# A change to a kernel

A Trainium2 kernel in raw Bass. Each change is traced through the code before it is run; then its result is given, and at the end why.

## The inputs

The reference program's inputs, by name, type and shape:

~~~text
x: float32 [8, 256, 512]
ctx_2048: float32 [8, 256, 512]
g_xattn: float32 [1]
g_ffn: float32 [1]
L0_xattn_Wq: float32 [256, 256]
L0_xattn_bq: float32 [256]
L0_xattn_Wk: float32 [256, 256]
L0_xattn_bk: float32 [256]
L0_xattn_Wv: float32 [256, 256]
L0_xattn_bv: float32 [256]
L0_xattn_Wo: float32 [256, 256]
L0_xattn_bo: float32 [256]
L0_ffn_gate_w: float32 [12, 512]
L0_ffn_w1: float32 [12, 320, 512]
L0_ffn_w2: float32 [12, 512, 320]
L0_ffn_w3: float32 [12, 320, 512]
~~~

## The kernel

This version passes the check below. Parts that the changes do not touch are left out, as marked.

~~~python
from contextlib import ExitStack
import concourse.bass as bass
from concourse import mybir
ALU = mybir.AluOpType
ACT = mybir.ActivationFunctionType
AX_X = mybir.AxisListType.X
F32 = mybir.dt.float32
F16 = mybir.dt.float16
I32 = mybir.dt.int32
U32 = mybir.dt.uint32
U16 = mybir.dt.uint16
P = 128
EPS = 1e-5
class At:
    def __init__(self, i, mul, add):
        self.i, self.mul, self.add = i, mul, add
    def value(self, k=1, c=0):
        if self.i is None:
            return k * self.add + c
        return self.i * (k * self.mul) + (k * self.add + c)
    def before(self, n):
        return At(self.i, self.mul, self.add - n)
def wait(eng, sem, at, k, c=0, alone=None):
    if at.i is None and k * at.add + c <= 0:
        return
    assert k * at.add + c > 0, "a wait against nothing in a loop's first round"
    value = at.value(k, c)
    if alone is not None and at.i is not None:
        value = eng.to_reg(value)
        eng.wait_ge(alone, 1)
    eng.wait_ge(sem, value)
class Signals:
    def __init__(self, sem):
# ... lines 34 to 53 left out
        self.on = sem("on")
# ... lines 55 to 66 left out
def flamingo_kernel(nc, x, ctx_in, g_xattn, g_ffn, WqT, bq, WkT, bk, WvT, bv, WoT, bo, gateT, wall, out):
    B, C, T = x.shape
    H, DK = 16, C // 16
    CT, TT = C // P, T // P
    NE = gateT.shape[1]
    WCOL = wall.shape[2]
    FT = 3
    F = (WCOL - FT * T) // (2 * TT)
    assert -(-F // P) == FT
    FL = F - (FT - 1) * P
    TOP = 2
    TOK = B * C
    NT = TOK // P
    TILES = (TOP * TOK + NE * (P - 1)) // P
    SCALE = DK ** -0.5
    ZW = H * T // P
    G = H // 2
    SHIFT = 64.0
    PARTS = 3
    GROUPS, GH = H // 4, 4
    RING = 4
    UM = H * TT // 2
    Z_LEAST, Z_MOST = 1e-20, 1e30
    HOT = TOP * NT // 4
    LO = 2048.0
    TR = 4
    EB = 4
    HB = 2 * (FT - 1) + 1
    assert 2 * FL == P
    W2 = TT * 2 * F
    WS, HS = 256.0, 16.0
    WQ = WCOL // 4
    q_dram = nc.dram_tensor("q_parts", [2, C, T], F16).ap()
    k_dram = nc.dram_tensor("k_parts", [2, C, T], F16).ap()
    z_dram = nc.dram_tensor("inverse_sums", [GH, GROUPS, T], F32).ap()
    shift_dram = nc.dram_tensor("shift_rows", [H, T], F16).ap()
    xn_dram = nc.dram_tensor("tokens_normed", [TOK, 2 * T], F16).ap()
    w_dram = nc.dram_tensor("weight_parts", [NE, P, 2, WCOL], F16).ap()
# ... lines 105 to 108 left out
    with top:
        def sb(name, shape, dt=F32, stack=top):
            return stack.enter_context(nc.sbuf_tensor(name, shape, dt))
        def sem(name):
            return top.enter_context(nc.semaphore(name))
        res = sb("residual", [P, NT * T])
        ident = sb("ident", [P, P])
        ident16 = sb("ident16", [P, P], F16)
        ones = sb("ones", [P, P])
        below = sb("below", [P, P])
        gate = sb("gate", [P, TT, NE])
        lgT = sb("lgT", [NE, C])
        logits = sb("logits", [P, NT * NE])
        rows = sb("rows", [1, 2 * C + 2])
        cols = sb("cols", [P, 4 * CT + 5])
        ok = sb("ok", [P, ZW])
        ok_min = sb("ok_min", [P, 1])
        bad = sb("bad", [P, 1], U16)
        maxima = sb("maxima", [P, H * TT])
        shift_t = sb("shift_t", [H * TT, P], F16)
        neg_half = sb("neg_half", [P, CT])
        top8 = sb("top8", [P, NT, 8])
        idx8 = sb("idx8", [P, NT, 8], U32)
        iota_i = sb("iota_i", [P, P], I32)
        iota_f = sb("iota_f", [P, P])
        tok_i = sb("tok_i", [P, TOP * NT], I32)
        tok_f = sb("tok_f", [P, TOP * NT])
        keep_et = sb("keep_et", [P, NE * NT])
        att = ExitStack()
        Q = [sb(f"Q{i}", [P, G, T], F16, att) for i in range(2)]
        K = [sb(f"K{i}", [P, G, T], F16, att) for i in range(2)]
        V = [sb(f"V{i}", [P, TT, H, 2 * DK], F32, att) for i in range(2)]
# ... lines 141 to 144 left out
        kf = sb("kf", [P, CT, T], F32, att)
        qs = sb("qs", [P, 2, CT, T], F16, att)
        ks = sb("ks", [P, 2, CT, T], F16, att)
        osum = [sb(f"osum{i}", [P, GROUPS, T], F32, att) for i in range(2)]
        ocz = sb("ocz", [P, 2, CT, T], F32, att)
        oc, zc = ocz[:, 0], ocz[:, 1]
        w4 = ocz[:, :, :, :].rearrange("p a b t -> p (a b t)").rearrange("p (n k c) -> p n k c", n=4, k=CT)
        zl = sb("zl", [P, ZW], F32, att)
        zr = sb("zr", [P, ZW], F32, att)
        on = kf
        xn2 = sb("xn2", [P, CT, T], F32, att)
        xs2 = sb("xs2", [P, 2, CT, T], F16, att)
        wf = [sb(f"wf{i}", [P, WQ], F32, att) for i in range(2)]
        wp = [sb(f"wp{i}", [P, 2, WQ], F16, att) for i in range(2)]
        xT2 = sb("xT2", [P, CT, T], F32, att)
        w4s = sb("w4s", [P, 2, 4, CT, C], F16, att)
        cs = sb("cs", [P, 2, CT, T], F16, att)
        xs = sb("xs", [P, 2, CT, T], F16, att)
        os_ = sb("os", [P, 2, CT, T], F16, att)
        bv_all = sb("bv_all", [P, C], F32, att)
        stats = sb("stats", [P, CT, 6], F32, att)
        mv = sb("mv", [P, CT, 2], F32, att)
        veps = sb("veps", [P, CT], F32, att)
# ... lines 168 to 173 left out
        W = sb("W", [P, EB * 2 * WCOL], F16)
# ... lines 175 to 219 left out
        hh = [sb(f"hh{i}", [P, F]) for i in range(2)]
        hs = [sb(f"hs{i}", [P, 2 * F], F16) for i in range(2)]
        hT = [sb(f"hT{i}", [P, HB, P], F16) for i in range(2)]
        yo = [sb(f"yo{i}", [P, T]) for i in range(TR)]
        S = [top.enter_context(nc.psum_tensor(f"S{i}", [P, 2 * T], F32)) for i in range(2)]
        O = [top.enter_context(nc.psum_tensor(f"O{i}", [P, T], F32)) for i in range(2)]
        MA = top.enter_context(nc.psum_tensor("MA", [P, T], F32))
        MC = top.enter_context(nc.psum_tensor("MC", [P, T], F32))
        h1_ps, h3_ps = S[0][:, 0:F], S[0][:, T:T + F]
        xt_ps, ht_ps = S[1][:, 0:T].bitcast(F16), S[1][:, T:2 * T].bitcast(F16)
        y_ps = O[0]
        bq_c, bk_c, bo_c = (cols[:, n * CT:(n + 1) * CT] for n in range(3))
        bog_c = cols[:, 3 * CT:4 * CT]
        tg_c = cols[:, 4 * CT:4 * CT + 2]
        tgs_c = cols[:, 4 * CT + 4:4 * CT + 5]
        bv_r = rows[:, 0:C]
        g_r = rows[:, 2 * C:2 * C + 2]
        fast = Signals(lambda name: sem("f_" + name))
        slow = Signals(lambda name: sem("g_" + name))
        s_okall = sem("s_okall")
        s_oksum = sem("s_oksum")
        s_bad = sem("s_bad")
        s_rows = [sem(f"s_rows{i}") for i in range(2)]
        s_done = sem("s_done")
        def both_runs(eng, attention):
            attention(eng, fast, False)
            eng.wait_ge(s_bad, 1)
            with eng.If(eng.value_load(bad[0:1, 0:1], min_val=0, max_val=1) > 0):
                attention(eng, slow, True)
# ... lines 249 to 252 left out
        s_pool_c = sem("s_pool_c")
        s_num = sem("s_num")
        s_best = sem("s_best")
        s_hot = sem("s_hot")
# ... lines 257 to 259 left out
        s_bias = sem("s_bias")
        s_tanh = sem("s_tanh")
        s_bog = sem("s_bog")
        s_vone = sem("s_vone")
        A_USES = {n: k for k, n in enumerate(("k0", "k1", "q0", "q1", "v0", "v1"))}
        C_USES = {n: k for k, n in enumerate(("o0", "o1", "t0", "t1", "lg", "lt"))}
        NA, NCU = len(A_USES), len(C_USES)
        EXTRA = {3: "k0", 4: "k1", 5: "q0", 7: "q1", 8: "o0", 9: "v0", 10: "o1", 11: "v1", 12: "t0", 13: "t1",
                 14: "lg", 15: "lt"}
        ON_AT, XN2_AT = 6, 11
        OZ = 16 * 4 * GH
        VS = GROUPS * TT
        def quarters(t):
            if t.i is None and t.add == 0:
                steps, experts = (4, 6, 8, 11), (0,)
            elif t.i is None and t.add == 1:
                steps, experts = (0, 2, 4, 6, 8, 10, 12, 14), (1, 2)
            elif t.i is None and t.add == B:
                steps, experts = (0, 2, 4, 6, 8, 10, 12, 13), (NE - 3, NE - 2)
            elif t.i is None and t.add == B + 1:
                steps, experts = (7, 7, 9, 9), (NE - 1,)
            else:
                steps, experts = (0, 5, 9, 12), (t.before(-1),)
            experts = [e if isinstance(e, At) else At(None, 0, e) for e in experts]
            return [(v, experts[n // 4], n % 4) for n, v in enumerate(steps)]
        def slots(eng, slot):
            slot(eng, At(None, 0, 0), 0, True, False, False)
            slot(eng, At(None, 0, 1), 1, True, True, False)
            with eng.Fori(0, (B - 2) // 2) as i:
                slot(eng, At(i, 2, 2), 0, True, True, True)
                slot(eng, At(i, 2, 3), 1, True, True, True)
            slot(eng, At(None, 0, B), 0, False, True, True)
            slot(eng, At(None, 0, B + 1), 1, False, False, True)
        s_r = sem("s_r")
        s_wexp = sem("s_wexp")
# ... lines 295 to 300 left out
        s_wf = [sem(f"s_wf{i}") for i in range(2)]
        s_whi, s_wlo = sem("s_whi"), sem("s_wlo")
        s_wst = [sem(f"s_wst{i}") for i in range(2)]
# ... lines 304 to 316 left out
        def tiles(eng, step):
            first = TR - 1
            rounds = (TILES - first - 1) // TR
            for n in range(first):
                step(eng, At(None, 0, n), n)
            with eng.Fori(0, rounds) as i:
                for n in range(first, first + TR):
                    step(eng, At(i, TR, n), n)
            for n in range(first + rounds * TR, TILES):
                step(eng, At(None, 0, n), n)
# ... lines 327 to 332 left out
        def _(sp):
            sp.dma_start(w4[:, 0, :, :], WkT.rearrange("(k p) n -> p k n", p=P)).then_inc(s_const, 16)
            def attention(sp, g, guard):
                sp.sem_inc(g.oz, 16)
                sp.sem_inc(g.xnst, 16)
                def load_batch(b, par):
                    sp.dma_start(ctx_sb[par][:, :, :],
                                 c_v[bass.ds(b.value(), 1)].rearrange("b p m t -> p (b m) t")).then_inc(g.xc, 16)
                    sp.dma_start(res[:, bass.ds(b.value(CT * T), CT * T)].rearrange("p (m t) -> p m t", m=CT),
                                 x_v[bass.ds(b.value(), 1)].rearrange("b p m t -> p (b m) t")).then_inc(g.xc, 16)
                def slot(sp, t, par, a, b_, c):
                    if b_ and guard:
                        bb = t.before(1)
                        wait(sp, g.shld, bb, 32, 0, s_bog)
                        wait(sp, g.shift, bb, 1, 1, s_bog)
                        sp.dma_start(shift_dram.rearrange("h (n p) -> (h n) p", p=P), shift_t[:, :])\
                            .then_inc(g.shst, 16)
                        wait(sp, g.shst, bb, 16, 16, s_bog)
                        for s in range(2):
                            row = 64 * s + PARTS * DK
                            sp.dma_start(Q[1 - par][row:row + 1, :, :],
                                         shift_dram.rearrange("(a g s) t -> s a g t", s=2, a=1)[s]).then_inc(g.shld, 16)
                    if a:
                        wait(sp, g.xc, t, 32, 0, s_bog)
                        wait(sp, g.a_free, t, NA, -NA)
                        load_batch(t, par)
                    if c:
                        bc = t.before(2)
                        wait(sp, g.os, bc, GROUPS, GROUPS, s_bog)
                        wait(sp, g.on, bc, 1, 1)
                        sp.dma_start(zl[:, :], osum[par][DK::2 * DK, :, :]).then_inc(g.zl, 16)
                        for half in range(2):
                            for j in range(GH):
                                if (half, j) == (1, 0):
                                    wait(sp, g.rz, bc, 1, 1)
                                    sp.dma_start(z_dram.rearrange("j g t -> (j g t)").rearrange("(p n) -> p n", p=P),
                                                 zr[:, :]).then_inc(g.zst, 16)
                                dst0 = 64 * half + DK * j
                                src = osum[par][2 * DK * j:2 * DK * j + DK, half::2, :]
                                sp.dma_start(oc[dst0:dst0 + DK, :, :], src).then_inc(g.oz, 16)
                        wait(sp, g.zst, bc, 16, 16)
                        for half in range(2):
                            for j in range(GH):
                                dst0 = 64 * half + DK * j
                                src = z_dram[j:j + 1, half::2, :].to_broadcast([DK, CT, T])
                                sp.dma_start(zc[dst0:dst0 + DK, :, :], src).then_inc(g.oz, 16)
                    if a:
                        wait(sp, g.qk, t, 16 * 4 * PARTS, 0, s_bog)
                        wait(sp, g.kl, t, 1, 1)
                        sp.dma_start(k_dram.rearrange("h (m p) t -> p h m t", p=P), ks[:, :, :, :]).then_inc(g.qkst, 16)
                        wait(sp, g.ql, t, 1, 1)
                        sp.dma_start(q_dram.rearrange("h (m p) t -> p h m t", p=P), qs[:, :, :, :]).then_inc(g.qkst, 16)
                        wait(sp, g.qkst, t, 32, 32, s_bog)
                        wait(sp, g.full, t, 2 * VS, -2 * VS)
                        sp.wait_ge(s_rows[par], 4)
                        for s in range(2):
                            for r, (qp, kp) in enumerate(((0, 0), (1, 0), (0, 1))):
                                for stack, dram, part in ((Q, q_dram, qp), (K, k_dram, kp)):
                                    src = dram[part].rearrange("(g s c) t -> s c g t", s=2, c=DK)[s]
                                    sp.dma_start(stack[par][64 * s + DK * r:64 * s + DK * (r + 1), :, :], src)\
                                        .then_inc(g.qk, 16)
                    if c:
                        bc = t.before(2)
                        wait(sp, g.c_free, bc, NCU, C_USES["o1"] + 2, s_bog)
                        sp.dma_start(out_v[bass.ds(bc.value(), 1)].rearrange("b p m t -> p (b m) t"),
                                     res[:, bass.ds(bc.value(CT * T), CT * T)].rearrange("p (m t) -> p m t", m=CT))\
                            .then_inc(g.outst, 16)
                        wait(sp, g.x2l, bc, 1, 1, s_bog)
                        dst = xn_dram[bass.ds(bc.value(C), C)].rearrange("(m p) (h t) -> p h m t", p=P, h=2)
                        sp.dma_start(dst, xs2[:, :, :, :]).then_inc(g.xnst, 16)
                slots(sp, slot)
                sp.wait_ge(g.xnst, 16 * B + 16)
                sp.wait_ge(g.outst, 16 * B)
            both_runs(sp, attention)
            sp.sem_inc(s_stored, 1)
            sp.wait_ge(s_pool_c, 5)
            for n in range(TT):
                sp.dma_start(out[TOK:TOK + P, n * P:(n + 1) * P], ones[:, :]).then_inc(s_spare, 16)
            for n in range(2):
                sp.wait_ge(s_wst[n], 16 * 2 * NE)
            for e in range(EB // 2, NE):
                if e == EB:
                    sp.wait_ge(s_table, 1)
                if e >= EB:
                    end = sp.value_load(table[0:1, 2 * TILES + e - EB:2 * TILES + e - EB + 1], min_val=1,
                                        max_val=TILES + 1)
                    sp.wait_ge(s_y, end)
                sp.wait_ge(s_wr, 16 * e)
                sp.dma_start(W[:, (e % EB) * 2 * WCOL:(e % EB + 1) * 2 * WCOL],
                             w_dram[e].rearrange("p h n -> p (h n)")).then_inc(s_wr, 16)
            sp.wait_ge(s_wr, 16 * NE)
        @block.gpsimd
        def _(pool):
            pool.memset(ident[:, :], 0.0).then_inc(s_pool_c, 1)
            pool.memset(ones[:, :], 1.0).then_inc(s_pool_c, 1)
            pool.memset(neg_half[:, :], -0.5).then_inc(s_pool_c, 1)
            pool.wait_ge(s_pool_c, 3)
            pool.affine_select(out=ident[:, :], in_=ident[:, :], compare_op=ALU.not_equal, fill=1.0, base=0,
                               pattern=[[-1, P]], channel_multiplier=1).then_inc(s_pool_c, 1)
            pool.affine_select(out=below[:, :], in_=ones[:, :], compare_op=ALU.is_gt, fill=0.0, base=0,
                               pattern=[[1, P]], channel_multiplier=-1).then_inc(s_pool_c, 1)
            pool.wait_ge(s_pool_c, 5)
            pool.tensor_copy(ident16[:, :], ident[:, :]).then_inc(s_vone, 1)
            for i in range(2):
                pool.memset(V[i][:, :, :, DK:2 * DK], 1.0).then_inc(s_vone, 1)
            pool.iota(iota_i[:, :], pattern=[[1, P]], base=0, channel_multiplier=0).then_inc(s_num, 1)
            pool.iota(tok_i[:, :], pattern=[[0, TOP], [P, NT]], base=0, channel_multiplier=1).then_inc(s_num, 1)
            pool.memset(keep_et[:, :], 1.0).then_inc(s_num, 1)
            pool.wait_ge(s_num, 3)
            pool.tensor_copy(iota_f[:, :], iota_i[:, :]).then_inc(s_num, 1)
            pool.tensor_copy(tok_f[:, :], tok_i[:, :]).then_inc(s_num, 1)
            pool.memset(keep_et[:, ::NT], 0.0).then_inc(s_num, 1)
            def attention(pool, g, guard):
                def lo_part(b, parts, f, hi, lo):
                    wait(pool, hi, b, 1, 1)
                    pool.tensor_tensor(parts[:, 1], f[:, :, :], parts[:, 0], ALU.subtract).then_inc(lo, 1)
                def slot(pool, t, par, a, b_, c):
                    if a:
                        pool.wait_ge(s_pool_c, 5)
                        lo_part(t, cs, ctx_sb[par], g.ch, g.cl)
                        wait(pool, g.mv, t, CT, CT, s_pool_c)
                        pool.tensor_scalar(veps[:, :], mv[:, :, 1], EPS, None, ALU.add).then_inc(g.veps, 1)
                        wait(pool, g.veps, t, 1, 1)
                        pool.tensor_tensor(rstd[:, :], veps[:, :], neg_half[:, :], ALU.pow).then_inc(g.rstd, 1)
                        lo_part(t, xs, xn, g.xh, g.xl)
                        lo_part(t, ks, kf, g.kh, g.kl)
                    if c:
                        lo_part(t.before(2), os_, on, g.oh, g.ol)
                    if a:
                        lo_part(t, qs, qf, g.qh, g.ql)
                    if c:
                        bc = t.before(2)
                        wait(pool, g.mv2, bc, CT, CT, s_pool_c)
                        pool.tensor_scalar(veps2[:, :], mv2[:, :, 1], EPS, None, ALU.add).then_inc(g.veps2, 1)
                        wait(pool, g.veps2, bc, 1, 1)
                        pool.tensor_tensor(rstd2[:, :], veps2[:, :], neg_half[:, :], ALU.pow).then_inc(g.rstd2, 1)
                        wait(pool, g.x2h, bc, 1, 1)
                        pool.tensor_tensor(xs2[:, 1], xn2[:, :, :], xs2[:, 0], ALU.subtract).then_inc(g.x2l, 1)
                slots(pool, slot)
            both_runs(pool, attention)
# ... lines 473 to 478 left out
            def gather(j):
                if j >= TR:
                    pool.wait_ge(s_xt, j - TR + 1)
                pool.indirect_dma_start(out=xg[j % TR][:, :], out_offset=None, in_=xn_dram[:, :],
                                        in_offset=bass.IndirectOffsetOnAxis(ap=slot_tok[:, j:j + 1], axis=0))\
                    .then_inc(s_xg[j % TR], 16)
# ... lines 485 to 489 left out
            for j in range(TILES):
# ... lines 491 to 493 left out
                pool.indirect_dma_start(out=out[:, :],
                                        out_offset=bass.IndirectOffsetOnAxis(ap=slot_out[:, j:j + 1], axis=0),
                                        in_=yo[j % TR][:, :], in_offset=None, compute_op=ALU.add)\
                    .then_inc(s_add, 16)
# ... lines 498 to 501 left out
        def _(act):
            act.dma_start(bv_r, bv.rearrange("(a n) -> a n", a=1)).then_inc(s_rowc, 16)
            for n, g_ in enumerate((g_xattn, g_ffn)):
                act.dma_start(g_r[:, n:n + 1], g_.rearrange("(a n) -> a n", a=1)).then_inc(s_rowc, 16)
            for dst, src in ((bq_c, bq), (bk_c, bk), (bo_c, bo)):
                act.dma_start(dst, src).then_inc(s_const2, 16)
            for n, src in enumerate((WqT, WvT, WoT)):
                act.dma_start(w4[:, n + 1, :, :], src.rearrange("(k p) n -> p k n", p=P)).then_inc(s_const2, 16)
            act.dma_start(gate[:, :, :], gateT.rearrange("(k p) n -> p k n", p=P)).then_inc(s_const2, 16)
            act.wait_ge(s_bias, 2)
            act.activation(tg_c, cols[:, 4 * CT + 2:4 * CT + 4], ACT.Tanh).then_inc(s_tanh, 1)
            def shift_rows():
                for r0 in (64 * s + 32 for s in range(2)):
                    one = ones[r0:r0 + 32, 0:1].to_broadcast([32, G * T])
                    for stack, factor in ((Q, 0.0), (K, SHIFT)):
                        act.activation(stack[0][r0:r0 + 32, :, :].rearrange("p g t -> p (g t)"), one, ACT.Copy,
                                       scale=factor).then_inc(s_rows[0], 1)
            def attention(act, g, guard):
                def load_quarter(e, c):
                    act.dma_start(wf[c % 2][:, :], wall[bass.ds(e.value(), 1), :, c * WQ:(c + 1) * WQ]
                                  .rearrange("e p n -> p (e n)")).then_inc(s_wf[c % 2], 16)
                def store_quarter(e, c):
                    wait(act, s_wlo, e, 4, c + 1, s_bias)
                    act.dma_start(w_dram[bass.ds(e.value(), 1), :, :, c * WQ:(c + 1) * WQ]
                                  .rearrange("e p h n -> p (e h) n"), wp[c % 2][:, :, :]).then_inc(s_wst[c % 2], 16)
                    e, c = (e, c + 2) if c < 2 else (e.before(-1), c - 2)
                    if e.i is not None or e.add < NE:
                        load_quarter(e, c)
                if not guard:
                    act.wait_ge(g.xc, 32)
                    for n in range(2):
                        load_quarter(At(None, 0, 0), n)
                    shift_rows()
                def slot(act, t, par, a, b_, c):
                    splits = [] if guard else quarters(t)
                    if not b_:
                        for _, e, c in splits:
                            store_quarter(e, c)
                        return
                    b = t.before(1)
                    for u in range(2 * VS):
                        wait(act, g.full, b, 2 * VS, u + 1)
                        wait(act, g.pv, b, VS, u // 2 - RING // 2 + 1)
                        act.activation(prob[:, u % RING, :], S[u % 2][:, :], ACT.Exp, scale=SCALE).then_inc(g.exp, 1)
                        for v, e, c in splits:
                            if u == 2 * min(v + 2, VS - 1) + 1:
                                store_quarter(e, c)
                slots(act, slot)
                act.wait_ge(g.pv, B * VS)
                act.wait_ge(g.oz, OZ * B + 16)
            both_runs(act, attention)
            for n in range(2):
                act.wait_ge(s_wst[n], 16 * 2 * (NE - 1))
            for e in range(EB // 2):
                if e >= 1:
# ... lines 557 to 561 left out
            def gate_tile(act, j, n):
                wait(act, s_h1, j, 1, 1)
                if n >= 2:
                    wait(act, s_hh, j, 1, -1)
                act.activation(act1[n % 2][:, :], h1_ps, ACT.Silu, scale=1.0 / WS).then_inc(s_silu, 1)
            def hi_part(act, j, n):
                wait(act, s_hh, j, 1, 1)
                if n >= 2:
                    wait(act, s_ht, j, 1, -1)
                act.activation(hs[n % 2][:, 0:F], hh[n % 2][:, :], ACT.Copy).then_inc(s_hi, 1)
            def weigh(act, j, n):
                wait(act, s_y, j, 1, 2)
                if n >= TR:
                    wait(act, s_add, j, 16, 16 - 16 * TR)
                act.activation(yo[n % TR][:, :], y_ps[:, :], ACT.Copy, scale=slot_w[:, bass.ds(j.value(), 1)])\
                    .then_inc(s_yo, 1)
            def step(act, j, n):
                gate_tile(act, j, n)
                hi_part(act, j, n)
                if n >= 1:
                    weigh(act, j.before(1), n - 1)
            act.wait_ge(s_tok, 3)
            tiles(act, step)
            weigh(act, At(None, 0, TILES - 1), TILES - 1)
        @block.vector
        def _(dve):
            def split_projections(ns):
                for n in ns:
                    dve.tensor_scalar(w4s[:, 0, n], w4[:, n], WS, None, ALU.mult).then_inc(s_w4, 1)
                    dve.wait_ge(s_w4, 2 * n + 1)
                    dve.scalar_tensor_tensor(out=w4s[:, 1, n], in0=w4[:, n], scalar=WS, in1=w4s[:, 0, n],
                                             op0=ALU.mult, op1=ALU.subtract).then_inc(s_w4, 1)
            dve.wait_ge(s_const, 16)
            split_projections((0,))
            dve.wait_ge(s_init, 1)
            dve.tensor_copy(bv_all[:, :], MA[:, 0:C]).then_inc(s_bias, 1)
            dve.tensor_copy(cols[:, 4 * CT + 2:4 * CT + 4], MA[:, C:C + 2]).then_inc(s_bias, 1)
            steps = [0]
            def done(ins):
                steps[0] += 1
                ins.then_inc(s_r, 1)
                return steps[0]
            def then(n):
                dve.wait_ge(s_r, n)
            def best(sem_best, n0, n1):
                for n in range(n0, n1):
                    dve.max(top8[:, n, :], logits[:, n * NE:(n + 1) * NE]).then_inc(sem_best, 1)
                dve.wait_ge(sem_best, n1 - n0)
                for n in range(n0, n1):
                    dve.max_index(idx8[:, n, :], top8[:, n, :], logits[:, n * NE:(n + 1) * NE]).then_inc(sem_best, 1)
                dve.wait_ge(sem_best, 2 * (n1 - n0))
            def attention(dve, g, guard):
                dve.sem_inc(g.c_free, 1)
                dve.sem_inc(g.on, 1)
                dve.sem_inc(g.ol, 1)
                if not guard:
                    dve.memset(ok[:, :], 1.0).then_inc(g.ok, 1)
                def rest(b, m, n=1):
                    return res[:, bass.ds(b.value(CT * T, m * T), n * T)]
                def split_quarter(e, c):
                    wait(dve, s_wf[c % 2], e, 16 * 2, 16 * (c // 2 + 1), s_tanh)
                    wait(dve, s_wst[c % 2], e, 16 * 2, 16 * (c // 2), s_tanh)
                    dve.tensor_scalar(wp[c % 2][:, 0], wf[c % 2][:, :], WS, None, ALU.mult).then_inc(s_whi, 1)
                    wait(dve, s_whi, e, 4, c + 1)
                    dve.scalar_tensor_tensor(out=wp[c % 2][:, 1], in0=wf[c % 2][:, :], scalar=WS,
                                             in1=wp[c % 2][:, 0], op0=ALU.mult, op1=ALU.subtract).then_inc(s_wlo, 1)
                def slot(dve, t, par, a, b_, c):
                    bb, bc = t.before(1), t.before(2)
                    if b_ and guard:
                        wait(dve, g.turned, bb, 1)
                        for u in range(UM):
                            wait(dve, g.raw, bb, UM, u + 1)
                            dve.tensor_reduce(maxima[:, 2 * u:2 * u + 2],
                                              S[u % 2][:, :].rearrange("p (n t) -> p n t", n=2), AX_X, ALU.max)\
                                .then_inc(g.top, 1)
                        wait(dve, g.turned, bb, 1, 1)
                        wait(dve, g.shst, bb, 16)
                        dve.tensor_scalar(shift_t[:, :], O[0][0:H * TT, 0:P], -1.0 / SHIFT, None, ALU.mult)\
                            .then_inc(g.shift, 1)
                    if c:
                        for m in range(CT):
                            dve.tensor_scalar(rest(bc, m), rest(bc, m), bog_c[:, m:m + 1], None, ALU.add)\
                                .then_inc(g.xb, 1)
                    splits = [] if guard else quarters(t)
                    for v, e, n in splits:
                        if v == 0:
                            split_quarter(e, n)
                    if c:
                        wait(dve, g.zl, bc, 16, 16)
                        if not guard:
                            for n, (bound, op) in enumerate(((Z_LEAST, ALU.is_ge), (Z_MOST, ALU.is_le))):
                                wait(dve, g.ok, bc, 2, 1 + n)
                                dve.scalar_tensor_tensor(out=ok[:, :], in0=zl[:, :], scalar=bound,
                                                         in1=ok[:, :], op0=op, op1=ALU.mult).then_inc(g.ok, 1)
                        dve.reciprocal(zr[:, :], zl[:, :]).then_inc(g.rz, 1)
                        if not (a or b_) and not guard:
# ... lines 658 to 664 left out
                    if a:
                        wait(dve, g.xc, t, 32, 32, s_tanh)
                        wait(dve, g.a_full, t, NA)
                        dve.tensor_copy(cs[:, 0], ctx_sb[par][:, :, :]).then_inc(g.ch, 1)
                        for m in range(CT):
                            dve.bn_stats(stats[:, m, :], rest(t, m)).then_inc(g.bst, 1)
                        for m in range(CT):
                            wait(dve, g.bst, t, CT, m + 1, s_tanh)
                            dve.bn_aggr(mv[:, m, :], stats[:, m, :]).then_inc(g.mv, 1)
                    for v in range(VS):
                        what = EXTRA.get(v)
                        if t.i is None and t.add == 0 and not guard and v == VS - 1:
                            for r0 in (64 * s + 32 for s in range(2)):
                                dve.memset(Q[1][r0:r0 + 32, :, :], 0.0).then_inc(s_rows[1], 1)
                                dve.memset(K[1][r0:r0 + 32, :, :], SHIFT).then_inc(s_rows[1], 1)
                        if t.i is None and t.add == 0 and not guard and v == 3:
                            split_projections((2, 3))
                            dve.wait_ge(s_tanh, 1)
                            dve.tensor_scalar(bog_c, bo_c, tg_c[:, 0:1], None, ALU.mult).then_inc(s_bog, 1)
                            dve.tensor_scalar(tgs_c, tg_c[:, 0:1], 1.0 / WS, None, ALU.mult).then_inc(s_bog, 1)
                            dve.wait_ge(s_bog, 2)
                        if t.i is None and t.add == 0 and not guard and v == 2:
                            dve.wait_ge(s_const2, 16 * NCONST2)
                            split_projections((1,))
                        if a and v == 2:
                            wait(dve, g.rstd, t, 1, 1)
                            wait(dve, g.xl, t, 1)
                            for m in range(CT):
                                dve.tensor_scalar(xn[:, m, :], rest(t, m), mv[:, m, 0:1], rstd[:, m:m + 1],
                                                  ALU.subtract, ALU.mult).then_inc(g.xn, 1)
                            wait(dve, g.xn, t, CT, CT)
                            dve.tensor_copy(xs[:, 0], xn[:, :, :]).then_inc(g.xh, 1)
                        if c and v == ON_AT:
                            wait(dve, g.oz, bc, OZ, OZ + 16)
                            wait(dve, g.ol, bc, 1, 1)
                            if a:
                                wait(dve, g.kl, t, 1, 1)
                            dve.tensor_tensor(on[:, :, :], oc[:, :, :], zc[:, :, :], ALU.mult).then_inc(g.on, 1)
                            wait(dve, g.on, bc, 1, 2)
                            dve.tensor_copy(os_[:, 0], on[:, :, :]).then_inc(g.oh, 1)
# ... lines 705 to 729 left out
                        if c and what in C_USES:
                            wait(dve, g.c_full, bc, NCU, C_USES[what] + 1)
                            if what[0] == "o":
                                m = int(what[1])
                                wait(dve, g.xb, bc, CT, m + 1)
                                dve.scalar_tensor_tensor(out=rest(bc, m), in0=MC[:, :], scalar=tgs_c,
                                                         in1=rest(bc, m), op0=ALU.mult, op1=ALU.add).then_inc(g.c_free, 1)
                            elif what[0] == "t":
                                dve.tensor_copy(xT2[:, int(what[1]), :], MC[:, :]).then_inc(g.c_free, 1)
# ... lines 739 to 743 left out
                            if what == "o1":
                                for m in range(CT):
                                    wait(dve, g.c_free, bc, NCU, m + 2, s_tanh)
                                    dve.bn_stats(stats2[:, m, :], rest(bc, m)).then_inc(g.bst2, 1)
                                for m in range(CT):
                                    wait(dve, g.bst2, bc, CT, m + 1, s_tanh)
                                    dve.bn_aggr(mv2[:, m, :], stats2[:, m, :]).then_inc(g.mv2, 1)
                        if c and v == XN2_AT:
                            wait(dve, g.rstd2, bc, 1, 1)
                            wait(dve, g.xnst, bc, 16, 16)
                            for m in range(CT):
                                dve.tensor_scalar(xn2[:, m, :], rest(bc, m), mv2[:, m, 0:1], rstd2[:, m:m + 1],
                                                  ALU.subtract, ALU.mult).then_inc(g.xn2, 1)
                            wait(dve, g.xn2, bc, CT, CT)
                            dve.tensor_copy(xs2[:, 0], xn2[:, :, :]).then_inc(g.x2h, 1)
# ... lines 759 to 772 left out
            best(s_best, NT - CT, NT)
            dve.tensor_tensor(dl[:, :], top8[:, :, 1], top8[:, :, 0], ALU.subtract).then_inc(s_wexp, 1)
            last = done(dve.tensor_copy(idxf[:, :, :], idx8[:, :, 0:TOP].rearrange("p n k -> p k n")))
            then(last)
            dve.wait_ge(s_num, 6)
            e_row = iota_f[:, 0:NE].unsqueeze(1).to_broadcast([P, NT, NE])
            for k in range(TOP):
# ... lines 780 to 841 left out
            PAIRS = TOP * NT
# ... lines 843 to 872 left out
            then(last)
            dve.tensor_scalar(table[:, TILES:2 * TILES], et_f[:, :], float(2 * WCOL), None, ALU.mult).then_inc(s_table, 1)
            dve.wait_ge(s_tab, 2)
            last = done(dve.tensor_scalar(slot_w[:, :], MA[:, TILES:2 * TILES], 1.0 / (LO * WS * HS), None, ALU.mult))
            then(last)
            dve.scalar_tensor_tensor(out=slot_w[:, :], in0=MA[:, 0:TILES], scalar=1.0 / (WS * HS), in1=slot_w[:, :],
                                     op0=ALU.mult, op1=ALU.add).then_inc(s_tok, 1)
            def x_out(dve, j, n):
                wait(dve, s_xt, j, 1, 1)
                if n >= 2:
                    wait(dve, s_h, j, 1, -1)
                dve.tensor_copy(xT[n % 2][:, :, :], xt_ps.rearrange("p (k n) -> p k n", n=P)).then_inc(s_xT, 1)
            def step(dve, j, n):
# ... lines 886 to 889 left out
                wait(dve, s_h, j, 1, 1)
                dve.scalar_tensor_tensor(out=hh[par][:, :], in0=h3_ps, scalar=HS / WS, in1=act1[par][:, :],
                                         op0=ALU.mult, op1=ALU.mult).then_inc(s_hh, 1)
                if n < TILES - 1:
                    x_out(dve, At(j.i, j.mul, j.add + 1), n + 1)
                wait(dve, s_hi, j, 1, 1)
                dve.tensor_tensor(hs[par][:, F:F + FL], hh[par][:, F - FL:F], hs[par][:, F - FL:F], ALU.subtract)
                dve.tensor_tensor(hs[par][:, F + FL:2 * F], hh[par][:, 0:F - FL], hs[par][:, 0:F - FL], ALU.subtract)\
                    .then_inc(s_lo, 1)
                wait(dve, s_ht, j, 1, 1)
                if n >= 2:
                    wait(dve, s_y, j, 1)
                dve.tensor_copy(hT[par][:, :, :], ht_ps[:, 0:HB * P].rearrange("p (k n) -> p k n", n=P))\
                    .then_inc(s_hT, 1)
            x_out(dve, At(None, 0, 0), 0)
            tiles(dve, step)
        @block.tensor
        def _(pe):
            pe.wait_ge(s_rowc, 16 * 3)
            pe.wait_ge(s_pool_c, 5)
            pe.matmul(MA[:, 0:C], ones[0:1, :], bv_r, start=True, stop=True)
            pe.matmul(MA[:, C:C + 2], ones[0:1, :], g_r, start=True, stop=True).then_inc(s_init, 1)
            pe.wait_ge(s_bias, 2)
            def attention(pe, g, guard):
                def scores(b, par, v):
# ... lines 915 to 917 left out
                    for n in range(2):
                        u = 2 * v + n
                        wait(pe, g.exp, b, 2 * VS, u - 1)
                        for s in range(2):
                            r0 = 64 * s
                            last = pe.matmul(S[u % 2][:, s * T:(s + 1) * T],
                                             K[par][r0:r0 + PARTS * DK + 1, 2 * g4 + n, st * P:(st + 1) * P],
                                             Q[par][r0:r0 + PARTS * DK + 1, 2 * g4 + n, :], start=True, stop=True)
                        last.then_inc(g.full, 1)
                def row_maxima(b, par):
# ... lines 928 to 939 left out
                    wait(pe, g.top, b, UM, UM)
                    wait(pe, g.os, b, GROUPS, 0, s_bias)
                    pe.transpose(O[0][0:H * TT, 0:P], maxima[:, :], ident[:, :]).then_inc(g.turned, 1)
                    wait(pe, g.shld, b, 32, 32)
                def values(b, par, v):
                    g4, st = divmod(v, TT)
                    if v == 0:
                        wait(pe, g.a_free, b, NA, A_USES["v1"] + 1)
                        pe.wait_ge(s_vone, 3)
                    wait(pe, g.exp, b, 2 * VS, 2 * v + 2)
                    if st == 0:
# ... lines 951 to 957 left out
                PASSES = ((0, 0), (1, 0), (0, 1))
# ... lines 959 to 975 left out
                def three(bank, w, m, src, b, hi, lo, first, c):
                    for n, (wp_, xp) in enumerate(PASSES):
                        if first and n == 0:
                            if w == 3 and b.i is not None:
                                pe.wait_ge(s_w4, 8)
                            wait(pe, hi, b, 1, 1)
                        if first and xp == 1:
                            wait(pe, lo, b, 1, c)
                        for k in range(CT):
                            last = pe.matmul(bank[:, :], w4s[:, wp_, w, k, m * P:(m + 1) * P], src[:, xp, k, :],
                                             start=(n == 0 and k == 0), stop=(n == len(PASSES) - 1 and k == CT - 1))
                    return last
                def output(b, what):
                    wait(pe, g.c_free, b, NCU, C_USES[what] + 1, s_bias if what == "lt" else None)
                    if what[0] == "o":
                        m = int(what[1])
# ... lines 992 to 1006 left out
                def slot(pe, t, par, a, b_, c):
                    bb, bc = t.before(1), t.before(2)
                    first = t.i is None and t.add == 1
                    last_b = t.i is None and t.add == B
                    if b_ and guard:
                        row_maxima(bb, 1 - par)
                    if b_ and (first or guard):
                        scores(bb, 1 - par, 0)
                    if not (a or b_) and not guard:
                        pe.wait_ge(g.c_free, NCU * (B - 1) + 1)
                        pe.wait_ge(s_okall, 1)
                        pe.matmul(MC[:, 0:1], ones[:, :], ok_min[:, :], start=True, stop=True).then_inc(s_oksum, 1)
                        pe.wait_ge(s_bad, 1)
                    for v in range(VS):
                        if b_ and v + 1 < VS:
                            scores(bb, 1 - par, v + 1)
                        what = EXTRA.get(v)
                        if a and what in A_USES:
                            project(t, par, what)
                        if c and what in C_USES:
                            output(bc, what)
                        if b_:
                            if v == VS - 1 and not last_b and not guard:
                                scores(t, par, 0)
                            values(bb, 1 - par, v)
# ... lines 1032 to 1052 left out
            def turn_x(j, n):
                pe.wait_ge(s_xg[n % TR], At(j.i, j.mul // TR, j.add // TR).value(16, 16))
                wait(pe, s_xT, j, 1)
                for k in range(2 * TT):
                    last = pe.transpose(xt_ps[:, k * P:(k + 1) * P], xg[n % TR][:, k * P:(k + 1) * P], ident16[:, :])
                last.then_inc(s_xt, 1)
            def weights_of(j):
                landed = pe.value_load(table[0:1, bass.ds(j.value(), 1)], min_val=16, max_val=16 * NE)
                return landed, ((landed - 16) & (16 * (EB - 1))) * (2 * WCOL // 16)
            def hidden(j, par, off):
                for n, (ps, full) in enumerate(((h1_ps, s_h1), (h3_ps, s_h))):
                    for k in range(TT):
                        for xp, w in ((0, 0), (0, 1), (1, 0)):
                            last = pe.matmul(ps, xT[par][:, xp * TT + k, :],
                                             W[:, bass.ds(off + (w * WCOL + (2 * k + n) * F), F)],
                                             start=(k == 0 and (xp, w) == (0, 0)),
                                             stop=(k == TT - 1 and (xp, w) == (1, 0)))
                    last.then_inc(full, 1)
            def turn_h(j, par):
                wait(pe, s_lo, j, 1, 1)
                wait(pe, s_hT, j, 1)
                for k in range(HB):
                    c = (F + FL if k % 2 else 0) + k // 2 * P if k < HB - 1 else F - FL
                    last = pe.transpose(ht_ps[:, k * P:(k + 1) * P], hs[par][:, c:c + P], ident16[:, :])
                last.then_inc(s_ht, 1)
            def down(j, par, off):
                wait(pe, s_hT, j, 1, 1)
                wait(pe, s_yo, j, 1)
                products = [(2 * k + hp, P, k, w) for k in range(FT - 1) for hp, w in ((0, 0), (0, 1), (1, 0))]
                products += [(HB - 1, FL, FT - 1, 1), (HB - 1, P, FT - 1, 0)]
                for n, (block, rows_, k, w) in enumerate(products):
                    last = pe.matmul(y_ps[:, :], hT[par][0:rows_, block, :],
                                     W[0:rows_, bass.ds(off + (w * WCOL + W2 + k * T), T)],
                                     start=(n == 0), stop=(n == len(products) - 1))
                last.then_inc(s_y, 1)
# ... lines 1088 to 1104 left out
def kernel(**inputs):
# ... lines 1106 to 1110 left out
    NE, F, T = w1.shape
    FT = -(-F // P)
# ... lines 1113 to 1116 left out
    wall = np.concatenate([w13.transpose(0, 2, 1, 3).reshape(NE, P, -1),
                           w2T.reshape(NE, FT, P, T).transpose(0, 2, 1, 3).reshape(NE, P, -1)], axis=2)
# ... lines 1119 to 1129 left out
    args = [nc.dram_tensor(k, v.shape, mybir.dt.from_np(v.dtype), kind="ExternalInput").ap()
            for k, v in arrays.items()]
    B, C, T = a["x"].shape
    out = nc.dram_tensor("out", [B * C + P, T], F32, kind="ExternalOutput").ap()
# ... lines 1134 to 1137 left out
~~~

## The check

Each version is built for the chip and then run in the instruction-level simulator with its race detector on. The run must end, and the outputs must be finite and agree with the reference within bounds. A version can fail by a data race, a semaphore race, a deadlock, NaN or inf, wrong values, a read of memory that it has not written, or a refusal by the build. The simulator fills memory that was never written with NaN and refuses most reads of bytes that still belong to an earlier tile.

## Change 1, to the kernel above

~~~diff
--- before.py
+++ after.py
@@ -127,6 +127,8 @@
         maxima = sb("maxima", [P, H * TT])
         shift_t = sb("shift_t", [H * TT, P], F16)
         neg_half = sb("neg_half", [P, CT])
+        wf = [sb(f"wf{i}", [P, WQ], F32) for i in range(2)]
+        wp = [sb(f"wp{i}", [P, 2, WQ], F16) for i in range(2)]
         top8 = sb("top8", [P, NT, 8])
         idx8 = sb("idx8", [P, NT, 8], U32)
         iota_i = sb("iota_i", [P, P], I32)
@@ -154,8 +156,6 @@
         on = kf
         xn2 = sb("xn2", [P, CT, T], F32, att)
         xs2 = sb("xs2", [P, 2, CT, T], F16, att)
-        wf = [sb(f"wf{i}", [P, WQ], F32, att) for i in range(2)]
-        wp = [sb(f"wp{i}", [P, 2, WQ], F16, att) for i in range(2)]
         xT2 = sb("xT2", [P, CT, T], F32, att)
         w4s = sb("w4s", [P, 2, 4, CT, C], F16, att)
         cs = sb("cs", [P, 2, CT, T], F16, att)
@@ -236,6 +236,7 @@
         g_r = rows[:, 2 * C:2 * C + 2]
         fast = Signals(lambda name: sem("f_" + name))
         slow = Signals(lambda name: sem("g_" + name))
+        s_rowq = sem("s_rowq")
         s_okall = sem("s_okall")
         s_oksum = sem("s_oksum")
         s_bad = sem("s_bad")
@@ -277,7 +278,7 @@
             elif t.i is None and t.add == B:
                 steps, experts = (0, 2, 4, 6, 8, 10, 12, 13), (NE - 3, NE - 2)
             elif t.i is None and t.add == B + 1:
-                steps, experts = (7, 7, 9, 9), (NE - 1,)
+                steps, experts = (7, 7), (NE - 1,)
             else:
                 steps, experts = (0, 5, 9, 12), (t.before(-1),)
             experts = [e if isinstance(e, At) else At(None, 0, e) for e in experts]
@@ -384,7 +385,8 @@
                         sp.dma_start(q_dram.rearrange("h (m p) t -> p h m t", p=P), qs[:, :, :, :]).then_inc(g.qkst, 16)
                         wait(sp, g.qkst, t, 32, 32, s_bog)
                         wait(sp, g.full, t, 2 * VS, -2 * VS)
-                        sp.wait_ge(s_rows[par], 4)
+                        sp.wait_ge(s_rows[par], 4 if par else 2)
+                        sp.wait_ge(s_rowq, 2)
                         for s in range(2):
                             for r, (qp, kp) in enumerate(((0, 0), (1, 0), (0, 1))):
                                 for stack, dram, part in ((Q, q_dram, qp), (K, k_dram, kp)):
@@ -409,7 +411,7 @@
             for n in range(TT):
                 sp.dma_start(out[TOK:TOK + P, n * P:(n + 1) * P], ones[:, :]).then_inc(s_spare, 16)
             for n in range(2):
-                sp.wait_ge(s_wst[n], 16 * 2 * NE)
+                sp.wait_ge(s_wst[n], 16 * 2 * (NE - 1))
             for e in range(EB // 2, NE):
                 if e == EB:
                     sp.wait_ge(s_table, 1)
@@ -417,6 +419,9 @@
                     end = sp.value_load(table[0:1, 2 * TILES + e - EB:2 * TILES + e - EB + 1], min_val=1,
                                         max_val=TILES + 1)
                     sp.wait_ge(s_y, end)
+                if e == NE - 1:
+                    for n in range(2):
+                        sp.wait_ge(s_wst[n], 16 * 2 * NE)
                 sp.wait_ge(s_wr, 16 * e)
                 sp.dma_start(W[:, (e % EB) * 2 * WCOL:(e % EB + 1) * 2 * WCOL],
                              w_dram[e].rearrange("p h n -> p (h n)")).then_inc(s_wr, 16)
@@ -442,6 +447,11 @@
             pool.tensor_copy(iota_f[:, :], iota_i[:, :]).then_inc(s_num, 1)
             pool.tensor_copy(tok_f[:, :], tok_i[:, :]).then_inc(s_num, 1)
             pool.memset(keep_et[:, ::NT], 0.0).then_inc(s_num, 1)
+            pool.wait_ge(s_num, 6)
+            pool.wait_ge(s_vone, 3)
+            pool.memset(Q[0][32:64, :, :], 0.0).then_inc(s_rowq, 1)
+            pool.wait_ge(s_rowq, 1)
+            pool.memset(Q[0][96:128, :, :], 0.0).then_inc(s_rowq, 1)
             def attention(pool, g, guard):
                 def lo_part(b, parts, f, hi, lo):
                     wait(pool, hi, b, 1, 1)
@@ -510,28 +520,25 @@
             act.dma_start(gate[:, :, :], gateT.rearrange("(k p) n -> p k n", p=P)).then_inc(s_const2, 16)
             act.wait_ge(s_bias, 2)
             act.activation(tg_c, cols[:, 4 * CT + 2:4 * CT + 4], ACT.Tanh).then_inc(s_tanh, 1)
-            def shift_rows():
-                for r0 in (64 * s + 32 for s in range(2)):
-                    one = ones[r0:r0 + 32, 0:1].to_broadcast([32, G * T])
-                    for stack, factor in ((Q, 0.0), (K, SHIFT)):
-                        act.activation(stack[0][r0:r0 + 32, :, :].rearrange("p g t -> p (g t)"), one, ACT.Copy,
-                                       scale=factor).then_inc(s_rows[0], 1)
+            def load_quarter(e, c):
+                act.dma_start(wf[c % 2][:, :], wall[bass.ds(e.value(), 1), :, c * WQ:(c + 1) * WQ]
+                              .rearrange("e p n -> p (e n)")).then_inc(s_wf[c % 2], 16)
+            def store_quarter(e, c):
+                wait(act, s_wlo, e, 4, c + 1, s_bias)
+                act.dma_start(w_dram[bass.ds(e.value(), 1), :, :, c * WQ:(c + 1) * WQ]
+                              .rearrange("e p h n -> p (e h) n"), wp[c % 2][:, :, :]).then_inc(s_wst[c % 2], 16)
+                e, c = (e, c + 2) if c < 2 else (e.before(-1), c - 2)
+                if e.i is not None or e.add < NE:
+                    load_quarter(e, c)
             def attention(act, g, guard):
-                def load_quarter(e, c):
-                    act.dma_start(wf[c % 2][:, :], wall[bass.ds(e.value(), 1), :, c * WQ:(c + 1) * WQ]
-                                  .rearrange("e p n -> p (e n)")).then_inc(s_wf[c % 2], 16)
-                def store_quarter(e, c):
-                    wait(act, s_wlo, e, 4, c + 1, s_bias)
-                    act.dma_start(w_dram[bass.ds(e.value(), 1), :, :, c * WQ:(c + 1) * WQ]
-                                  .rearrange("e p h n -> p (e h) n"), wp[c % 2][:, :, :]).then_inc(s_wst[c % 2], 16)
-                    e, c = (e, c + 2) if c < 2 else (e.before(-1), c - 2)
-                    if e.i is not None or e.add < NE:
-                        load_quarter(e, c)
                 if not guard:
                     act.wait_ge(g.xc, 32)
                     for n in range(2):
                         load_quarter(At(None, 0, 0), n)
-                    shift_rows()
+                    for r0 in (64 * s + 32 for s in range(2)):
+                        act.activation(K[0][r0:r0 + 32, :, :].rearrange("p g t -> p (g t)"),
+                                       ones[r0:r0 + 32, 0:1].to_broadcast([32, G * T]), ACT.Copy, scale=SHIFT)\
+                            .then_inc(s_rows[0], 1)
                 def slot(act, t, par, a, b_, c):
                     splits = [] if guard else quarters(t)
                     if not b_:
@@ -580,6 +587,8 @@
                 hi_part(act, j, n)
                 if n >= 1:
                     weigh(act, j.before(1), n - 1)
+                if j.i is None and 1 <= j.add <= 2:
+                    store_quarter(At(None, 0, NE - 1), j.add + 1)
             act.wait_ge(s_tok, 3)
             tiles(act, step)
             weigh(act, At(None, 0, TILES - 1), TILES - 1)
@@ -610,6 +619,13 @@
                 for n in range(n0, n1):
                     dve.max_index(idx8[:, n, :], top8[:, n, :], logits[:, n * NE:(n + 1) * NE]).then_inc(sem_best, 1)
                 dve.wait_ge(sem_best, 2 * (n1 - n0))
+            def split_quarter(e, c):
+                wait(dve, s_wf[c % 2], e, 16 * 2, 16 * (c // 2 + 1), s_tanh)
+                wait(dve, s_wst[c % 2], e, 16 * 2, 16 * (c // 2), s_tanh)
+                dve.tensor_scalar(wp[c % 2][:, 0], wf[c % 2][:, :], WS, None, ALU.mult).then_inc(s_whi, 1)
+                wait(dve, s_whi, e, 4, c + 1)
+                dve.scalar_tensor_tensor(out=wp[c % 2][:, 1], in0=wf[c % 2][:, :], scalar=WS,
+                                         in1=wp[c % 2][:, 0], op0=ALU.mult, op1=ALU.subtract).then_inc(s_wlo, 1)
             def attention(dve, g, guard):
                 dve.sem_inc(g.c_free, 1)
                 dve.sem_inc(g.on, 1)
@@ -618,13 +634,6 @@
                     dve.memset(ok[:, :], 1.0).then_inc(g.ok, 1)
                 def rest(b, m, n=1):
                     return res[:, bass.ds(b.value(CT * T, m * T), n * T)]
-                def split_quarter(e, c):
-                    wait(dve, s_wf[c % 2], e, 16 * 2, 16 * (c // 2 + 1), s_tanh)
-                    wait(dve, s_wst[c % 2], e, 16 * 2, 16 * (c // 2), s_tanh)
-                    dve.tensor_scalar(wp[c % 2][:, 0], wf[c % 2][:, :], WS, None, ALU.mult).then_inc(s_whi, 1)
-                    wait(dve, s_whi, e, 4, c + 1)
-                    dve.scalar_tensor_tensor(out=wp[c % 2][:, 1], in0=wf[c % 2][:, :], scalar=WS,
-                                             in1=wp[c % 2][:, 0], op0=ALU.mult, op1=ALU.subtract).then_inc(s_wlo, 1)
                 def slot(dve, t, par, a, b_, c):
                     bb, bc = t.before(1), t.before(2)
                     if b_ and guard:
@@ -901,6 +910,8 @@
                     wait(dve, s_y, j, 1)
                 dve.tensor_copy(hT[par][:, :, :], ht_ps[:, 0:HB * P].rearrange("p (k n) -> p k n", n=P))\
                     .then_inc(s_hT, 1)
+                if j.i is None and j.add < 2:
+                    split_quarter(At(None, 0, NE - 1), j.add + 2)
             x_out(dve, At(None, 0, 0), 0)
             tiles(dve, step)
         @block.tensor
~~~

### Trace

**Step 1. The hunks, in order.**
1. `wf`, `wp` are allocated on `top`.
2. Their `att` allocations are removed.
3. New semaphore `s_rowq`.
4. `quarters` for slot B+1 has steps `(7, 7)`: only quarters 0 and 1 of expert NE-1.
5. SP waits `s_rows[par] >= 4 if par else 2` and `s_rowq >= 2`.
6. SP's first `s_wst` wait becomes `32*(NE-1)`.
7. SP waits `s_wst[n] >= 32*NE` before loading expert NE-1.
8. Pool memsets `Q[0][32:64]` and `Q[0][96:128]`, counted on `s_rowq`.
9. ACT: `load_quarter` and `store_quarter` are hoisted; `shift_rows` is cut to `K[0]`.
10. ACT `step` stores quarters 2 and 3 at tiles 1 and 2.
11. DVE: `split_quarter` is hoisted (two hunks).
12. DVE `step` splits quarters 2 and 3 at tiles 0 and 1.

**Step 2. Space (hunks 1, 2).** `wf` and `wp` take 2·WQ·4 + 2·2·WQ·2 = 16·WQ = 4·WCOL bytes a partition. During attention the total is unchanged. After `att` is released they stand beside `W`, which is 4·2·WCOL·2 = 16·WCOL bytes. `2*FL == P` gives FL = 64, F = 320. `MC[P, T]` in one bank and `S[P, 2T]` suggest T = 512, so TT = 4, WCOL = 8·320 + 3·512 = 4096. The growth is then 16 KiB beside a `W` of 64 KiB. The release of `att` and the allocations of lines 168-173 and 175-219 are left out, so the total cannot be formed. The move is needed, since tile-phase splits use these buffers.

The move also shifts addresses: a later tensor that reused the bytes of `wf`/`wp` now lands on other `att` bytes. Their guards lie partly in unprinted lines.

**Step 3. Constant rows of `Q[0]`, `K[0]` (hunks 5, 8, 9).** Does the count agree? ACT now issues two activations, r0 = 32 and 96, so `s_rows[0]` ends at 2, matching `2` for par 0. DVE still issues four memsets on `s_rows[1]`, matching `4`. Pool brings `s_rowq` to 2.

SP's DMAs write rows 64s+0..47, overlapping the memset rows 32..47 and 96..111. Both waits precede them, so the writes are ordered. PE reads row 48 (`r0 + PARTS*DK + 1` rows); its wait at the head of `scores` is in lines 915-917, left out, but the `g.qk` increments come from DMAs issued after `s_rowq >= 2`.

The memset is GpSimd on SBUF, F16, starting at partitions 32 and 96 with 32 partitions: legal for that engine. `pool.wait_ge(s_num, 6)` and `s_vone >= 3` count Pool's own six and three increments. `s_rowq >= 1` can only be met by the first memset, as the second issues after it. Closed.

ACT's read of `ones` is unchanged in place, behind `s_bias >= 2`, which follows `s_init` and PE's `s_pool_c >= 5`.

**Step 4. Counts of the quarter pipeline.** Each expert adds 32 to each `s_wf[n]` and `s_wst[n]`, and 4 to `s_whi`, `s_wlo`. Let L = NE-1.
- Slot B+1, DVE splits c = 0, 1 of L; `s_wlo` reaches 4L+2.
- ACT (`not b_`) stores c = 0, 1: `s_wst[n]` reaches 32L+16. Each store issues the load of c+2, so `s_wf[n]` reaches 32L+32.
- Tile 0, DVE `split_quarter(L, 2)`: waits `s_wf[0] >= 32L+32`, `s_wst[0] >= 32L+16`; both are reachable from attention. It overwrites `wp[0]` after store 0 landed. `s_wlo` = 4L+3.
- Tile 1, DVE `split_quarter(L, 3)`: the same on index 1; `s_wlo` = 4L+4.
- ACT tile 1: `store_quarter(L, 2)` waits `s_wlo >= 4L+3`; tile 2: c = 3 waits 4L+4. `e.before(-1).add == NE`, so no further load. `s_wst[n]` ends at 32·NE.

`tiles` runs n = 0, 1, 2 with `j.i is None` (`first = 3`); the tail tiles have large `j.add`, so each quarter is handled once. The load of c+2 into `wf[c%2]` follows the `s_wlo` wait, so the split has read it.

**Step 5. Cycle in the tile phase?** ACT step 1's store needs DVE's step 0 end, which needs `s_hi`, `s_ht` of tile 0 only. ACT step 2's store needs DVE's step 1 end: `s_hi` of tile 1, issued in ACT step 1, and PE's `turn_h(1)`. PE's tile loop (lines 1088-1104) is left out. The worst case is that tile 0, 1 or 2 needs expert L's weights, or PE looks ahead to them. SP loads L only after `s_y >= end` of expert L-EB and `s_wst >= 32·NE`. With TOK·TOP tokens spread over NE experts, tiles 0-3 belong to the first experts, whose loads do not wait on the new stores. No cycle on such data.

**Step 6. DMA semaphores with two transfers in flight.** The Trainium skill, "DMA: Bandwidth & Descriptors", warns that a wait on a semaphore shared by in-flight DMAs can be filled by the later one.
- `s_wst[n] >= 32L` on SP (hunk 6) and ACT: could store (L, 0) fill the count for store (L-1, 2)? Store (L, 0) follows `s_wlo >= 4L+1`, and that split waited `s_wst[0] >= 32L`. The value 32L is therefore reached whole before the next store issues. The printed ACT wait already uses this value.
- `s_wst[0] >= 32L+16` at tile 0: store (L, 2) issues only after this split's `s_wlo`. One transfer in flight.
- `s_wf[0] >= 32L+32`: the last load on that semaphore.
- `s_wst[n] >= 32·NE`: the final total.

**Step 7. `w_dram` reads.** SP loads e < L after `s_wst >= 32L`, covering all four quarters of experts 0..L-1. Expert L is read after 32·NE on both semaphores, so all its quarters are written, and the stores finish before SP ends. ACT loads e < 2 behind its unchanged wait.

**Step 8. What the old `32·NE` wait also ordered.** SP's first write into `W` (e = 2), which may alias `att` bytes, used to follow DVE's split at v = 9 of slot B+1. It still follows `both_runs`: `s_bad >= 1`, `g.xnst`, `g.outst`. `g.xnst` complete implies `x2l` of the last batch, after DVE's v = 11 and Pool's subtract, later than v = 9. So the weaker wait loses no ordering among printed lines, and in-flight loads of quarters 2, 3 now target `top` memory that `W` cannot alias.

**Step 9. Neighbours of the new DVE work.** `split_quarter` keeps `wait(dve, s_whi, e, 4, c + 1)` between its two instructions: 4L+3 and 4L+4, met by its own increment. It touches only `wf`, `wp`. With `e.i is None` the `alone` semaphores are unused. If the guarded run executes, `splits` is empty and the counts are untouched.

**Step 10. Weighing.** No printed line gives a fault. The riskiest new access is the late store of expert L to `w_dram` against SP's read, closed by `sp.wait_ge(s_wst[n], 16 * 2 * NE)` under `e == NE - 1`. Remaining risks are unformed: SBUF space after the 16 KiB growth, and aliasing with shifted addresses. The forecast is a pass.

Verdict before the run: it passes the check (chance of passing: 77 in 100).

### Result

The version failed with a data race.

~~~text
RaceCondition: Serialization hazard (Pool instruction with Q7 core 0 writing SBUF partitions 96-111 then Pool instruction with Q7 core 6 writing SBUF partitions 96-111): the earlier instruction is Pool instruction #21 and engine Pool is only synchronized with Pool instructions through #20 when the current instruction issues; two Q7 cores both reading, or both writing, the same 16 SBUF partitions at the same time can corrupt data and hang the Pool engine (seen on trn2 hardware). Make the Pool engine wait for the earlier instruction's completion before it issues the current one.
Earlier instruction:
I-877 :  PL Memset wait:S[s_rowq]>=1 out=[dt.float16@Q0_set+393216:[[4096, 32], [1, 4096]]] mode=Const constant=0  update:S[s_rowq]++1
Current instruction:
I-880 :  PL TensorTensor wait:S[f_ch]>=1 out=[dt.float16@cs_set+1024:[[2048, 128], [1, 1024]]] in=[dt.float32@ctx0_set:[[1024, 128], [1, 1024]], dt.float16@cs_set:[[2048, 128], [1, 1024]]] op=AluOpType.subtract  update:S[f_cl]++1
~~~

## Trying a fix

The message names two Pool instructions. I-877, Pool instruction #21, waits `s_rowq >= 1`, so it is the memset of `Q[0][96:128]`. Its cores count from start partition 96, so core 0 writes 96-111. I-880 is the first `lo_part` subtract into `cs`. It starts at partition 0, so core 6 writes 96-111 there. Between them stand `pool.wait_ge(s_pool_c, 5)` and the wait `f_ch >= 1`, and neither counts #21. Pool is synchronized only through #20, the first memset. The change added the second memset with no wait on its own increment. One repair is to make Pool see `s_rowq >= 2` before its next compute instruction. A wait right after the memset covers every follower and runs once. The first memset already stands behind Pool's own `s_num` and `s_vone` counts and is covered by `s_rowq >= 1`.

~~~diff
--- before.py
+++ after.py
@@ -453,4 +453,5 @@
             pool.wait_ge(s_rowq, 1)
             pool.memset(Q[0][96:128, :, :], 0.0).then_inc(s_rowq, 1)
+            pool.wait_ge(s_rowq, 2)
             def attention(pool, g, guard):
                 def lo_part(b, parts, f, hi, lo):
~~~

The two memsets bring `s_rowq` to exactly 2 and depend on nothing after the new wait, so it cannot deadlock. The `cs` subtract then issues only after core 0 has finished partitions 96-111. SP's `s_rowq >= 2` is unaffected, and no space or other count changes. The remaining risk is a fault this early one hid: aliasing after the move of `wf` and `wp`, or the late stores of expert NE-1 in the tile phase, whose printed counts agree. Chance of passing: 83 in 100.

The patched version passed the check.

The run confirms that the wait on `s_rowq >= 2` cures the fault; the patched version was not run on a chip. It adds the missing order and keeps the whole change. It gives up only the overlap of the second memset with Pool's first subtract. The moved buffers and late stores passed as part of the whole; no run tested them alone.

## Why change 1 failed

Two Q7 cores must not both write, or both read, the same 16 partitions at once, even in different tensors. The rule comes from the message, and the Trainium skill, "GPSIMD Engine Reference", agrees that consecutive Pool instructions are no barrier between cores. Before the change ACT wrote these rows, and the printed Pool compute instructions all spanned 128 partitions from 0. The message reports corruption and hangs seen on trn2; the chip was not run.

The trace in hindsight. Step 3 went wrong. Its third paragraph ended: "`s_rowq >= 1` can only be met by the first memset, as the second issues after it. Closed." It checked legality, counts, SP's DMAs and the waits before and between the memsets. It did not look at the Pool instruction after the second memset. Step 9 examined neighbours for DVE only.

The printed code showed the gap. These are the only printed Pool compute instructions that start off partition 0. They are fenced before (`s_num >= 6`, `s_vone >= 3`) and between (`s_rowq >= 1`), though neither memset reads anything, yet nothing follows the last. Step 10's "No printed line gives a fault" is therefore false, and its choice of the late store of expert L as the riskiest new access missed the new memsets. Step 5 also misstated a need: DVE's step 0 does not need `s_hi` and `s_ht` of tile 0 only, since it waits for `s_h` of tile 0 and, in `x_out`, for `s_xt` of tile 1; no deadlock came of it, as the patched version keeps this order.

The numbers of steps 2 and 4 recount correctly: T = 512, WCOL = 4096, 16 KiB growth. The trace named no second fault; the patched version keeps the same allocations that it listed as risks.

To carry over. When a change adds a Pool instruction, compare the start partitions of its operands with those of the Pool instructions before and after it. Where two different cores would both write, or both read, the same 16 partitions in any tensors, or one core would read what another wrote, Pool must wait for the earlier instruction's completion before it issues the later one. A wait by another engine on that semaphore orders the next Pool instruction only if Pool in turn waits for something that the other engine does after its wait.
